# A change to a kernel

A Trainium2 kernel in raw Bass. Each change is traced through the code before it is run; then its result is given, and at the end why.

## The kernel

This version passes the check below. Parts that the changes do not touch are left out, as marked.

~~~python
from contextlib import ExitStack
import numpy as np
import concourse.bass as bass
from concourse import mybir
F32 = mybir.dt.float32
F16 = mybir.dt.float16
BF16 = mybir.dt.bfloat16
I32 = mybir.dt.int32
U32 = mybir.dt.uint32
ALU = mybir.AluOpType
ACT = mybir.ActivationFunctionType
AX = mybir.AxisListType.X
PE, DVE, ACTE, POOL = (mybir.EngineType.PE, mybir.EngineType.DVE, mybir.EngineType.Activation,
                       mybir.EngineType.Pool)
ds = bass.ds
P = 128
N, F, H = 6250, 32, 64
# ... lines 18 to 35 stand in the diff
NQ = -(-NT // P)
NCOL = max(NQ, 4)
GSLOT = 16
GT = P // GSLOT
HI = N // 64 + 1
PAD_NODE = HI * 64 - 1
NCK = -(-(-(-(E + GSLOT * N) // GSLOT)) // (2 * P)) * 2
NTS = NCK * CH
# ... lines 44 to 47 left out
RANKS = NSB * BLOCK_E
NPAIRS = NCK // 2
# ... lines 50 to 56 stand in the diff
assert (STEPS - EARLY) // DEEP == NCK // DEEP and NCK % DEEP == 0
FAR = 6.5e7
ROWS, COLS = HI + NA, 64 + ND1
assert ROWS <= P
# ... lines 61 to 72 left out
    def __init__(self, eng, sem, base=0, turns=None):
        self.eng, self.sem, self.base, self.n, self.turns = eng, sem, base, 0, turns
    def add(self, ins):
        ins.then_inc(self.sem, 1)
        self.n += 1
# ... lines 78 to 81 left out
    def do(self, ins):
        self.add(ins)
        self.wait()
def load_values(nc, engine, ap, most):
    _, values = nc.values_load_multi_w_load_instructions(
        ap, engines=(engine,), min_val=0, max_val=most,
        skip_runtime_bounds_check_because="the tables are clamped where they are made")
    return values
# ... lines 90 to 111 left out
def program(nc, x, src, dst, attr, wt, stn1_w, stn1_b, stn2_w, stn2_b, stn3_w, stn3_b, stn4_w,
            stn4_b, conv_w, conv_b, W1, b1, W2, b2, W3, b3, W4, b4, out):
    root = ExitStack()
    with root:
        g = Program(nc=nc)
        def sb(name, shape, dt=F32, ctx=root):
            return ctx.enter_context(nc.sbuf_tensor(name, shape, dt))
        used = []
        def sem(name):
            used.append(nc.alloc_semaphore(name=name))
            return used[-1]
# ... lines 123 to 128 left out
        g.sb, g.sem = sb, sem
        g.spare = sb("spare", [1, 2 * DEEP])
        def open_sent(pool, sent, at=0):
# ... lines 132 to 135 left out
        g.ranked = nc.dram_tensor("edges_by_rank", (RANKS + GSLOT, ROW_W), F32).ap()
        g.dst_idx = nc.dram_tensor("dst_by_rank", (NSB, P, CH), U32).ap()
        g.near_ranked = nc.dram_tensor("near_by_rank", (RANKS, H + F), F32).ap()
        g.local_rows = nc.dram_tensor("local_rows", (2, NQ * P, P), F16).ap()
# ... lines 140 to 146 stand in the diff
        g.h1_rows = nc.dram_tensor("h1_rows", (NBLK * P, H + F), F32).ap()
        g.near_h = nc.dram_tensor("near_h", (P * NTS, F), F32).ap()
        g.dst_rows = nc.dram_tensor("dst_rows", (NTS, P), F16).ap()
        g.t_rows = nc.dram_tensor("t_rows", (NBLK * P, 4), F32).ap()
        g.iota = sb("iota", [P, DST_SB], I32)
        g.iota16 = sb("iota16", [P, DST_SB], F16)
        g.iotaf = sb("iotaf", [P, DST_SB])
        g.nodecol_i = sb("nodecol_i", [P, NCOL], I32)
        g.nodecol = sb("nodecol", [P, NCOL])
        g.ident = sb("ident", [P, P])
        g.before = sb("before", [P, P], F16)
# ... lines 158 to 172 left out
        g.edges = sb("slot_edges", [P, NTS + 2 * CH, ROW_W], F32)
# ... lines 174 to 188 left out
            end_first_layer(g, c1, conv_b)
        recycle()
# ... lines 191 to 197 stand in the diff
                second_layer(g, c1, W1, b1, W2, b2, W3, b3, W4, b4, out)
def sort_edges(g, c, x, src, dst, attr, wt):
    nc, sem = g.nc, g.sem
    sb = lambda n, s, d=F32: g.sb(n, s, d, c)
# ... lines 202 to 209 left out
    acc = c.enter_context(nc.psum_tensor("acc_s", [P, 2, 512], F32))
    ptr = c.enter_context(nc.psum_tensor("ptr_s", [P, 2, 512], F32))
    pg = c.enter_context(nc.psum_tensor("pg_s", [P, 2, 2, 512], F32))
    HALF = STEP // 2
# ... lines 214 to 216 left out
        for hot, first, n, of in ((hot_row, 0, HI, hi16), (hot_row, HI, NA, sa16), (hot_col, 0, 64, lo),
                                  (hot_col, 64, ND1, sd16)):
# ... lines 219 to 223 left out
        for q, (bank, at) in enumerate(cells):
# ... lines 225 to 229 left out
    src_i, dst_i, tmp_i = (sbl(n, [P, ET], I32) for n in ("src_i", "dst_i", "tmp_i"))
# ... lines 231 to 238 left out
    s_hot, s_free, s_cells, s_rows = sem("s_hot_sa"), sem("s_hot_sa_free"), sem("s_cells"), sem("s_row_of_edge")
# ... lines 240 to 242 left out
    with nc.Block() as block:
        @block.sync
        def _(sp):
# ... lines 246 to 252 left out
            for buf, rows, done in ((attr_in[:, :, :], attr, s_attr), (wt_in[:, :].unsqueeze(2), wt, s_wt)):
                sp.dma_start(buf[0:FULL_E],
                             rows[0:FULL_E * ET, :].rearrange("(p t) k -> p t k", p=FULL_E)).then_inc(done, 16)
                if REST_E:
                    sp.dma_start(buf[FULL_E:FULL_E + 1, 0:REST_E],
                                 rows[FULL_E * ET:E, :].unsqueeze(0)).then_inc(done, 16)
# ... lines 259 to 276 left out
        def _(pool):
            pool.iota(g.iota[:, :], [[1, DST_SB]], 0, 0).then_inc(s_id, 1)
# ... lines 279 to 289 left out
            pool.tensor_copy(row_of[:, :, 3], dst_i[:, :]).then_inc(s_rows, 1)
        @block.scalar
        def _(act):
            act.wait_ge(s_wt, PARTS * 16)
            act.activation(edge[:, :, 2], wt_in[:, :], ACT.Copy).then_inc(s_copied, 1)
        @block.vector
# ... lines 296 to 302 stand in the diff
            dve.sem_inc(s_zeroed, 1)
            dve.wait_ge(s_id, 2)
            st.add(dve.tensor_copy(g.iota16[:, :], g.iota[:, :]))
            st.add(dve.tensor_copy(g.nodecol[:, :], g.nodecol_i[:, :]))
# ... lines 307 to 337 left out
            with dve.Fori(0, STEPS // 2) as i:
                for half in range(2):
                    k = i * 2 + half
                    dve.wait_ge(s_free, k + 1)
                    bucket_cells(dve, k, half).then_inc(s_hot, 1)
        @block.tensor
        def _(pe):
# ... lines 345 to 349 left out
            with pe.Fori(0, STEPS // 2) as i:
                for half in range(2):
                    pe.wait_ge(s_hot, i * 2 + half + 1)
                    count_up(pe, half).then_inc(s_free, 1)
    tab = ExitStack()
    sbt = lambda n, s, d=F32: g.sb(n, s, d, tab)
# ... lines 356 to 360 left out
    first = sbt("first_group", [HI, 64])
    first_u = sbt("first_group_u", [HI, 64], U32)
    cum_e, first_e, info = sbt("cum_edges", [HI, 64]), sbt("first_rank", [HI, 64]), sbt("info_s", [HI, 64, INFO_W])
    higher = sbt("higher", [HI, 3])
    tot_b, start_b = sbt("tot_b", [NA, STEP, ND1]), sbt("start_b", [NA, STEP, COLS])
    tot_all, start_all = sbt("tot_all", [ROWS, STEP, ND1]), sbt("start_all", [HI, STEP, COLS])
    tiles, tiles_i = sbt("bucket_tiles", [NA, ND]), sbt("bucket_tiles_i", [NA, ND], I32)
# ... lines 368 to 374 stand in the diff
    s_deg, s_scat, s_tick0, s_put = sem("s_degrees"), sem("s_group_node_sent"), sem("s_pool_turns_sb"), sem("s_degrees_put")
    s_init, s_ends, s_ends_in, s_tab, s_tab_in = (sem(n) for n in ("s_starts_in", "s_bucket_ends", "s_bucket_ends_in",
# ... lines 377 to 379 left out
    with nc.Block() as block:
# ... lines 381 to 393 left out
        def _(dve):
# ... lines 395 to 454 left out
            for q in range(NQ):
                st.add(dve.tensor_scalar(hit[:, 0:NBUCK], ends[:, :], g.nodecol[:, q:q + 1], None,
                                         ALU.is_le, ALU.add, accum_out=count_b[:, q:q + 1]))
                st.do(dve.tensor_scalar(hit[:, NBUCK:NBUCK + NA], ends[:, ND - 1:NBUCK:ND], g.nodecol[:, q:q + 1],
# ... lines 459 to 467 stand in the diff
            for m in range(2 * NTR):
                n = min(P, ET - m // 2 * P)
                act.wait_ge(s_tr, m + 1)
                if m >= 4:
                    act.wait_ge(s_out[m % 4], m // 4 * 16)
                act.activation(rows16[0:n, m % 4, :], ptr[0:n, m % 2, 0:P], ACT.Copy).then_inc(s_tr16, 1)
            act.wait_ge(s_var, 1)
            act.activation(g.std[:, :], g.var[:, :], ACT.Sqrt).then_inc(s_std, 1)
# ... lines 476 to 499 left out
        def _(sp):
# ... lines 501 to 504 left out
            sp.dma_start(g.bucket_ends.rearrange("(a d) -> a d", d=ND), cum_b[:, :]).then_inc(s_ends_in, 16)
# ... lines 506 to 512 left out
                             rows16[0:n, m % 4, :]).then_inc(s_out[m % 4], 16)
            for m in range(4):
# ... lines 515 to 521 stand in the diff
            sp.wait_ge(s_nodes, 32)
    tab.close()
    loads.close()
    idx_b = sb("bucket_idx", [P, ET], U32)
    rows = sb("hi_rows_in", [P, 2, 2, STEP * P], F16)
    rows_both, turned = sb("rows_both", [P, 2, STEP * P], F16), sb("hot_turned", [P, 2, STEP * P])
    same, same_b = sb("same_hi", [P, 2, STEP, P], F16), sb("same_a", [P, 2, STEP, P], F16)
    table = sb("start_table", [P, 2, 2, HALF * COLS])
# ... lines 530 to 535 left out
    s_row, s_row_free = [sem(f"s_hi_rows{h}") for h in range(2)], sem("s_hi_rows_free")
    s_turned = sem("s_hots_turned")
    s_hots, s_table, s_cnt, s_gat = (sem(n) for n in ("s_hots_s", "s_start_table", "s_counted", "s_places"))
    s_chosen, s_idx, s_idx_b = sem("s_chosen"), sem("s_slot_idx"), sem("s_bucket_idx")
    s_stage, s_sent = sem("s_slot_stage"), [sem(f"s_slots_sent{r}") for r in range(DEEP)]
    s_dve3, s_tick, s_idx_out = sem("s_dve_sc"), sem("s_pool_turns_sc"), sem("s_bucket_idx_out")
    LOOP = STEPS // DEEP
# ... lines 543 to 548 left out
    with nc.Block() as block:
        @block.sync
        def _(sp):
            sp.dma_start(g.h1_rows.rearrange("(b p) f -> p b f", p=P)[:, :, H:H + F], g.h[:, :, :]).then_inc(s_h_put, 16)
            with sp.Fori(0, STEPS // 2) as i:
                for half in range(2):
                    k = i * 2 + half
                    sp.wait_ge(s_row_free, k + 1)
                    for kind in range(2):
                        sp.dma_start(rows[:, half, kind, :],
                                     g.hi_rows[kind:kind + 1, ds(k * STEP, STEP), :].rearrange("o t e -> o (t e)")
                                     .to_broadcast([P, STEP * P])).then_inc(s_row[half], 16)
# ... lines 561 to 569 left out
        def _(dve):
# ... lines 571 to 615 left out
            def step(i, r, follows):
# ... lines 617 to 674 left out
    nc, sem = g.nc, g.sem
    sb = lambda n, s, d=F32: g.sb(n, s, d, c)
    blocks = [(b * P, min(P, NCK - b * P)) for b in range(-(-NCK // P))]
# ... lines 678 to 681 left out
    highest, earlier = sb("highest", [1, INFO_W, NB * P]), sb("earlier", [1, INFO_W, COL])
# ... lines 683 to 697 left out
        def _(sp):
            for b, (c0, n) in enumerate(blocks):
                sp.dma_start(info_in[0:n, b, :, :].rearrange("c j w -> c (j w)"),
                             g.group_info[c0 * P:(c0 + n) * P, :].rearrange("(c j) w -> c (j w)", j=P)).then_inc(s_in, 16)
            with nc.allow_non_contiguous_dma(reason="one value for a node"):
                sp.dma_start(g.rdeg[:, :], g.degrees.rearrange("(b p) o -> p (b o)", p=P)).then_inc(s_in, 16)
# ... lines 704 to 839 left out
        sb = lambda n, s, d=F32: g.sb(f"{tag}_{n}", s, d, c)
        self.rows, self.idx = sb("send_rows", [P, DEEP, STEP, EDGE_W]), sb("send_idx", [P, DEEP, STEP], U32)
        self.s_in = [g.sem(f"s_{tag}_send_rows_in{r}") for r in range(DEEP)]
        self.s_sent = [g.sem(f"s_{tag}_edges_sent{r}") for r in range(DEEP)]
        self.s_tick = g.sem(f"s_{tag}_pool_turns_send")
# ... lines 845 to 847 left out
    (block,) = load_values(g.nc, DVE, g.base[0:1, ds(k, 1)], NBLK - 2)
    at = total[:, :, :].rearrange("p b f -> p (b f)")[:, ds(block * width, 2 * width)]
    return dve.tensor_tensor(at, at, part, ALU.add)
def first_conv(g, c, stn1_w, stn1_b):
    nc, sem = g.nc, g.sem
    sb = lambda n, s, d=F32: g.sb(n, s, d, c)
# ... lines 854 to 868 left out
    low = sbl("member_low", [P, 32])
    sums = sbl("group_sums", [P, 2, H])
    hot = sbl("node_hot", [P, 2, 2 * P])
# ... lines 872 to 876 left out
    s_basis, s_prod, s_planes, s_weighed = (sem(n) for n in (
        "s_basis", "s_group_products", "s_group_planes", "s_groups_weighed"))
    s_out, s_hot, s_node, s_added = (sem(n) for n in ("s_group_sums_out", "s_node_hot", "s_node_sums", "s_nodes_added"))
    s_pe_turn = sem("s_pe_turns_weigh")
    LOOP = NCK // 2
    def all_chunks(eng, chunk):
        for half in range(2):
# ... lines 884 to 979 left out
                def node_hot(k, half):
                    dve.wait_ge(s_node, k + 1)
                    dve.tensor_scalar(hot[:, half, :], g.iotaf[:, 0:2 * P], g.node_in[:, ds(k, 1)], None,
                                      ALU.is_equal).then_inc(s_hot, 1)
                def add(k, half):
                    dve.wait_ge(s_node, k + 3)
                    dve.wait_ge(s_added, k + 1)
                    add_nodes(dve, g, pn[:, half, 0:2 * H], total, k, H).then_inc(s_added, 1)
# ... lines 988 to 1080 left out
                def chunk(i, half, made, left):
                    k = i * 2 + half
                    if left >= 1 or half == 0:
                        products(k + 1, 1 - half)
                    weigh(k, half)
                    if made >= 1:
                        node_sums(k - 1, 1 - half, made >= 2)
# ... lines 1088 to 1092 left out
    dst_i, part_i, low = sb("slot_dst", [P, NTS], I32), sb("slot_dst_part", [P, NTS], I32), sb("slot_dst_low", [P, NTS])
    rows16 = sb("rows16_dst", [P, 4, P], F16)
    s_low, s_turn, s_turn16, s_out_rows = sem("s_dst_low"), sem("s_dst_turned"), sem("s_dst_rows16"), [
        sem(f"s_dst_rows_out{n}") for n in range(4)]
# ... lines 1097 to 1102 left out
            def _(pe):
                pe.wait_ge(s_low, 1)
                for m in range(NTR):
                    n = min(P, NTS - m * P)
                    if m >= 2:
                        pe.wait_ge(s_turn16, m - 1)
                    pe.transpose(pd[0:n, m % 2, 0:P], low[:, m * P:m * P + n], g.ident[:, :]).then_inc(s_turn, 1)
            @block.scalar
            def _(act):
                act.wait_ge(s_min, 1)
                act.activation(e1[:, :, :], e1[:, :, :], ACT.Exp).then_inc(s_exp, 1)
                for m in range(NTR):
                    n = min(P, NTS - m * P)
                    act.wait_ge(s_turn, m + 1)
                    if m >= 4:
                        act.wait_ge(s_out_rows[m % 4], m // 4 * 16)
                    act.activation(rows16[0:n, m % 4, :], pd[0:n, m % 2, 0:P], ACT.Copy).then_inc(s_turn16, 1)
# ... lines 1120 to 1148 left out
def second_conv(g, c, w_dram):
    nc, sem = g.nc, g.sem
    sb = lambda n, s, d=F32: g.sb(f"c2_{n}", s, d, c)
# ... lines 1152 to 1154 left out
    HALF = CH // 2
    ROUNDS, TR = 4, CH // 4
    LOOP = NCK // 2
# ... lines 1158 to 1162 left out
    side, real = sb("side", [P, 2]), sb("real", [P, HALF, 2])
# ... lines 1164 to 1172 left out
    TURNS = EARLY // DEEP
    READY = NSB // 2
    hot = sb("node_hot", [P, 2 * P])
# ... lines 1176 to 1178 left out
    s_idx, s_tick, s_pe_turn = [sm(f"idx{b}") for b in range(2)], sm("turns"), sm("pe_turns")
    s_basis, s_outer, s_kept, s_used = sm("basis"), sm("outer"), sm("outer_kept"), sm("outer_used")
    s_turned, s_fold, s_y = sm("out_turned"), sm("out_folded"), sm("y")
    s_hot, s_node, s_added = sm("node_hot"), sm("node_sums"), sm("nodes_added")
    pa = c.enter_context(nc.psum_tensor("c2_pa", [P, 4, 512], F32))
    py = c.enter_context(nc.psum_tensor("c2_py", [P, 512], F32))
# ... lines 1185 to 1190 left out
        for half in range(2):
# ... lines 1192 to 1195 left out
        for half in range(2):
# ... lines 1197 to 1339 left out
            def add(k):
                dve.wait_ge(s_node, k + 1)
                dve.wait_ge(s_added, k + 1)
                add_nodes(dve, g, pn[:, 0:2 * width], total, k, width).then_inc(s_added, 1)
# ... lines 1344 to 1447 left out
    nc, sem = g.nc, g.sem
    sb = lambda n, s, d=F32: g.sb(n, s, d, c)
# ... lines 1450 to 1455 left out
            def _(sp):
                sp.dma_start(b2v[:, :], stn2_b.rearrange("(o f) -> o f", o=1).to_broadcast([P, H])).then_inc(s_b, 16)
# ... lines 1458 to 1469 left out
            def _(act):
                act.wait_ge(s_min, 1)
                act.activation(e2[:, :, :], e2[:, :, :], ACT.Exp).then_inc(s_exp, 1)
# ... lines 1473 to 1476 left out
    t, rest = sb("t", [P, NBLK, 4]), sb("t_rest", [P, 2, HB, 3])
# ... lines 1478 to 1486 left out
            def _(sp):
                with nc.allow_non_contiguous_dma(reason="a bias column"):
                    sp.dma_start(b3[:, :], stn3_b.rearrange("(f o) -> f o", o=1)).then_inc(s_w, 16)
                sp.dma_start(w3[:, :], stn3_w).then_inc(s_w, 16)
                sp.dma_start(w4[:, :], stn4_w).then_inc(s_w, 16)
                sp.dma_start(b4[:, :], stn4_b.rearrange("(o f) -> o f", o=1).to_broadcast([P, 3])).then_inc(s_w, 16)
                sp.wait_ge(s_ht, 1)
                sp.dma_start(g.t_rows.rearrange("(b p) w -> p b w", p=P), t[:, :, :]).then_inc(s_put, 16)
                sp.wait_ge(s_put, 16)
# ... lines 1496 to 1549 left out
def third_conv(g, c, x, w_dram):
    nc, sem = g.nc, g.sem
    sb = lambda n, s, d=F32: g.sb(f"c3_{n}", s, d, c)
    sm = lambda n: sem(f"s_c3_{n}")
    KP = P // F
    HALF = CH // 2
    ROUNDS, TR = 4, CH // 4
    LOOP = NCK // 2
# ... lines 1558 to 1565 left out
    side, real = sb("side", [P, 2]), sb("real", [P, HALF, 2])
# ... lines 1567 to 1571 left out
    hot = sb("node_hot", [P, 2 * P])
    own_idx = sb("own_idx", [P, DEEP], U32)
    own, own_wide, own_pos = sb("own_shift", [P, 2, 4]), sb("own_wide", [P, CH, 3]), sb("own_pos", [P, CH, 3])
    in_tile, of_group = sb("in_tile", [P, CH]), sb("of_group", [P, P])
    rows = sb("dst_rows_in", [P, 2, CH * P], F16)
# ... lines 1577 to 1581 left out
    s_back, s_row, s_own = ([sm(f"{n}{h}") for h in range(2)] for n in ("near_in", "dst_rows", "own_shifts_sent"))
    s_own_idx = sm("own_idx")
    s_tick, s_pe_turn = sm("turns"), sm("pe_turns")
    s_basis, s_outer, s_kept, s_used = sm("basis"), sm("outer"), sm("outer_kept"), sm("outer_used")
    s_turned, s_fold, s_y = sm("out_turned"), sm("out_folded"), sm("y")
    s_hot, s_node, s_added = sm("node_hot"), sm("node_sums"), sm("nodes_added")
# ... lines 1588 to 1591 left out
    py = c.enter_context(nc.psum_tensor("c3_py", [P, 512], F32))
# ... lines 1593 to 1600 left out
        for half in range(2):
# ... lines 1602 to 1610 left out
    with nc.Block() as block:
# ... lines 1612 to 1756 left out
            def add(k):
                dve.wait_ge(s_node, k + 1)
                dve.wait_ge(s_added, k + 1)
                add_nodes(dve, g, pn, total, k, F).then_inc(s_added, 1)
# ... lines 1761 to 1847 left out
        def _(pe):
# ... lines 1849 to 1910 left out
            def chunk(i, half, first, left):
# ... lines 1912 to 1934 left out
    nc, sem = g.nc, g.sem
    sb = lambda n, s, d=F32: g.sb(n, s, d, c)
# ... lines 1937 to 1941 left out
        def _(sp):
            sp.dma_start(bv[:, :], conv_b.rearrange("(o f) -> o f", o=1).to_broadcast([P, F])).then_inc(s_b, 16)
# ... lines 1944 to 1957 left out
        def _(act):
            act.wait_ge(s_var, 1)
            act.activation(g.std[:, :], g.var[:, :], ACT.Sqrt).then_inc(s_std, 1)
def bucket_rows(g, c):
    nc, sem = g.nc, g.sem
    rows16 = g.sb("rows16", [P, 2, P], F16, c)
    rest = g.sb("h_rest", [P, NBLK, F], F32, c)
    ptr = c.enter_context(nc.psum_tensor("ptr", [P, 2, 512], F32))
    s_edges, s_tr, s_tr16, s_rows_out = sem("s_edges_b"), sem("s_transposed"), sem("s_rows16"), sem("s_rows_out")
    s_dve, s_table = sem("s_dve_parts"), sem("s_tile_blocks_read")
# ... lines 1968 to 1974 stand in the diff
                n = min(P, NT - q * P)
                sp.wait_ge(s_tr16, m + 1)
                sp.dma_start(g.local_rows[kind, q * P:q * P + n, :], rows16[0:n, m % 2, :]).then_inc(s_rows_out, 16)
                sp.wait_ge(s_rows_out, (m + 1) * 16)
            sp.wait_ge(s_table, 16)
        @block.vector
        def _(dve):
            st = Steps(dve, s_dve)
            split_parts(dve, st, [g.hparts[:, :, k, :] for k in range(3)], g.h[:, :, :], rest[:, :, :])
        @block.scalar
        def _(act):
            for m in range(2 * NQ):
                n = min(P, NT - m // 2 * P)
                act.wait_ge(s_tr, m + 1)
                if m >= 2:
                    act.wait_ge(s_rows_out, (m - 1) * 16)
                act.activation(rows16[0:n, m % 2, :], ptr[0:n, m % 2, 0:P], ACT.Copy).then_inc(s_tr16, 1)
        @block.tensor
        def _(pe):
            pe.wait_ge(s_edges, 16)
            for m in range(2 * NQ):
                q, kind = m // 2, m % 2
                n = min(P, NT - q * P)
                if m >= 2:
                    pe.wait_ge(s_tr16, m - 1)
                pe.transpose(ptr[0:n, m % 2, 0:P], g.edges[:, q * P:q * P + n, kind], g.ident[:, :]).then_inc(s_tr, 1)
# ... lines 2001 to 2004 left out
    st.do(dve.scalar_tensor_tensor(z, z, 0.0, e, ALU.max, ALU.add))
# ... lines 2006 to 2017 stand in the diff
    s_w = sem("s_mlp_w")
    W_LOADS = sum(copies + P // F for _, _, _, copies in layers)
# ... lines 2020 to 2147 stand in the diff
                def equal(half, j, squares):
# ... lines 2149 to 2256 stand in the diff
        with nc.Block() as block:
            @block.vector
            def _(dve):
                dve.memset(cat[:, NBS:NBLK, F:2 * F], 0.0)
                dve.tensor_copy(cat[:, :, 0:F], acc[:, MI:MO].rearrange("p (b f) -> p b f", f=F))
                dve.tensor_copy(cat[:, 0:NBS, F:2 * F], acc[:, MO:MO + NBS * F].rearrange("p (b f) -> p b f", f=F))
                dve.tensor_copy(cat[:, :, 2 * F:3 * F], g.h[:, :, :]).then_inc(s_cat, 1)
                dve.wait_ge(s_cat, 1)
    NG = NBLK // 4
    STACK = P // F
# ... lines 2267 to 2278 left out
    with nc.Block() as block:
        @block.sync
        def _(sp):
            stores = 0
            for s in range(SUPERS):
                sp.wait_ge(s_res, s + 1)
                first, end = s * 4 * STACK, min((s + 1) * 4 * STACK, FULL_BLK)
                if first < end:
                    sp.dma_start(out[first * P:end * P, :].rearrange("(b p) f -> p b f", p=P),
                                 res[:, first:end, :]).then_inc(s_out, 16)
# ... lines 2289 to 2350 left out
        def _(dve):
            def add_up(s):
                dve.wait_ge(s_back, s + 1)
                first, n = s * 4 * STACK, stacked(s)
                blocks = slice(first, first + 4 * n)
                as_rows = lambda t: t[:, blocks, :].rearrange("p (r b) f -> p r b f", b=4)
                dve.tensor_tensor(as_rows(res), as_rows(g.x),
                                  pb[:, s % 2, :].rearrange("p (b r f) -> p r b f", b=4, f=F)[:, 0:n, :, :],
                                  ALU.add).then_inc(s_res, 1)
# ... lines 2360 to 2385 left out
~~~

## The check

Each version is built for the chip and then run in the instruction-level simulator with its race detector on. The run must end, and the outputs must be finite and agree with the reference within bounds. A version can fail by a data race, a semaphore race, a deadlock, NaN or inf, wrong values, a read of memory that it has not written, or a refusal by the build. The simulator fills memory that was never written with NaN and refuses most reads of bytes that still belong to an earlier tile. The race detector takes semaphore waits and drains, with what follows from them, as order. Queue order serves between TensorE's matmuls and transposes, except in the row-tile case below; on another engine it does not order a compute instruction's write after an earlier compute instruction's read, whatever the distance. It also counts as data races, when nothing orders them, two engines on one PSUM bank and 32-partition quadrant, reads included; two matmuls from different row tiles of one tiling mode into one bank and quadrant; and two Pool instructions in which different Q7 cores both read or both write the same 16 partitions, the cores being counted from each operand's start partition. A wait on an engine's compute instruction covers its earlier compute instructions. Most reads of SBUF or PSUM bytes last written under another tensor's name are refused, padding included.

## Change 1, to the kernel above

~~~diff
--- before.py
+++ after.py
@@ -18,18 +18,17 @@
 E = 200000
 ET = -(-E // (P * 32)) * 32
 FULL_E, REST_E = E // ET, E % ET
-SRC_SB, DST_SB = 256, 512
-SRC_SHIFT, DST_SHIFT = 8, 9
+SRC_SB, DST_SB = 256, 256
+SRC_SHIFT, DST_SHIFT = 8, 8
 NA, ND = -(-N // SRC_SB), -(-N // DST_SB)
 NBUCK = NA * ND
-NBLK = ND * DST_SB // P
+NBLK = -(-ND * DST_SB // (4 * P)) * 4
 FULL_BLK, REST = N // P, N % P
 KS, K3 = 5, 125
 CH = 16
 def chunks_for(buckets):
     tiles = (E + (P - 1) * buckets) // P
-    step = 2 * CH
-    return -(-tiles // step) * 2
+    return -(-tiles // CH)
 NCHK_B = chunks_for(NBUCK)
 NT = NCHK_B * CH
 EDGE_W = 3
@@ -50,7 +49,7 @@
 BLANK_E = RANKS + GSLOT - E
 STEP = 8
 DEEP = 4
-ND1 = ND + 1
+ND1 = NBLK * P // DST_SB + 1
 HB = NBLK // 2
 STEPS = ET // STEP
 EARLY = STEPS // DEEP // 4 * DEEP
@@ -140,7 +139,7 @@
         g.edge_rows = nc.dram_tensor("edge_rows", (P * ET, EDGE_W), F32).ap()
         g.edge_idx = nc.dram_tensor("edge_idx", (P * ET,), U32).ap()
         g.bucket_ends = nc.dram_tensor("bucket_ends", (NBUCK,), F32).ap()
-        g.tab_b = nc.dram_tensor("tab_b", (NQ * P,), I32).ap()
+        g.tab_b = nc.dram_tensor("tab_b", (NQ * P, 2), I32).ap()
         g.hi_rows = nc.dram_tensor("hi_rows", (2, ET, P), F16).ap()
         g.degrees = nc.dram_tensor("degrees", (NBLK * P, 1), F32).ap()
         g.group_info = nc.dram_tensor("group_info", (NCK * P, INFO_W), F32).ap()
@@ -191,7 +190,7 @@
         with ExitStack() as c:
             g.hparts = sb("hparts", [P, NBLK, 3, F], BF16, c)
             g.edges = sb("edges", [P, NT, EDGE_W], F32, c)
-            g.table_b = sb("table_b", [1, NQ * P], I32, c)
+            g.table_b = sb("table_b", [1, NQ * P, 2], I32, c)
             with ExitStack() as c1:
                 bucket_rows(g, c1)
             with ExitStack() as c1:
@@ -296,7 +295,7 @@
         def _(dve):
             st = Steps(dve, s_dve)
             st.add(dve.memset(src_i[:, :], PAD_NODE))
-            st.add(dve.memset(dst_i[:, :], ND * DST_SB))
+            st.add(dve.memset(dst_i[:, :], NBLK * P))
             st.add(dve.memset(attr_in[:, :, :], 0.0))
             st.add(dve.memset(wt_in[:, :], 0.0))
             st.do(dve.memset(g.x[:, :, :], 0.0))
@@ -368,7 +367,7 @@
     cum_b = sbt("row_ends", [NA, ND])
     ends, hit = sbt("all_ends", [P, NBUCK]), sbt("past_end", [P, NBUCK + NA])
     count_b, count_a = sbt("count_b", [P, NQ]), sbt("count_a", [P, NQ])
-    block_of = sbt("block_of_tile", [P, NQ], I32)
+    block_of = sbt("block_of_tile", [P, NQ, 2], I32)
     ln = NormBuffers(mean=g.mean, var=g.var, std=g.std, sq=sbt("ln_sq", [P, NBLK, F]))
     s_dve2, s_node, s_tot, s_pre, s_first = (sem(n) for n in ("s_dve_sb", "s_node_i", "s_row_totals", "s_row_starts",
                                                               "s_first_group"))
@@ -459,9 +458,10 @@
                                         None, ALU.is_le, ALU.add, accum_out=count_a[:, q:q + 1]))
             st.add(dve.tensor_scalar(count_b[:, :], count_b[:, :], float(NBUCK - 1), None, ALU.min))
             st.do(dve.tensor_scalar(count_a[:, :], count_a[:, :], float(NA - 1), None, ALU.min))
-            st.do(dve.scalar_tensor_tensor(count_b[:, :], count_a[:, :], float(16 - ND), count_b[:, :],
+            st.do(dve.scalar_tensor_tensor(count_b[:, :], count_a[:, :], float(-ND), count_b[:, :],
                                            ALU.mult, ALU.add))
-            st.do(dve.tensor_copy(block_of[:, :], count_b[:, :]))
+            st.add(dve.tensor_scalar(block_of[:, :, 0], count_b[:, :], float(DST_SB // P * F), None, ALU.mult))
+            st.do(dve.tensor_scalar(block_of[:, :, 1], count_a[:, :], float(SRC_SB // P * F), None, ALU.mult))
             dve.sem_inc(s_tab, 1)
         @block.scalar
         def _(act):
@@ -515,7 +515,7 @@
                 sp.wait_ge(s_out[m], -(-(2 * NTR - m) // 4) * 16)
             sp.wait_ge(s_tab, 1)
             with nc.allow_non_contiguous_dma(reason="small tables"):
-                sp.dma_start(g.tab_b.rearrange("(q p) -> p q", p=P), block_of[:, :]).then_inc(s_tab_in, 16)
+                sp.dma_start(g.tab_b.rearrange("(q p) k -> p q k", p=P), block_of[:, :, :]).then_inc(s_tab_in, 16)
             sp.wait_ge(s_tab_in, 16)
             sp.wait_ge(s_put, 16)
             sp.wait_ge(s_edge_out, 16)
@@ -1968,7 +1968,7 @@
     with nc.Block() as block:
         @block.sync
         def _(sp):
-            sp.dma_start(g.table_b[0:1, :], g.tab_b.rearrange("(o n) -> o n", o=1)).then_inc(s_table, 16)
+            sp.dma_start(g.table_b[0:1, :, :], g.tab_b.unsqueeze(0)).then_inc(s_table, 16)
             sp.dma_start(g.edges[:, :, :], g.edges_b.rearrange("(p t) w -> p t w", p=P)).then_inc(s_edges, 16)
             for m in range(2 * NQ):
                 q, kind = m // 2, m % 2
@@ -2006,12 +2006,15 @@
 def second_layer(g, c, W1, b1, W2, b2, W3, b3, W4, b4, out):
     nc, sem = g.nc, g.sem
     sb = lambda n, s, d=F32: g.sb(n, s, d, c)
-    NJD, NJS = DST_SB // P, SRC_SB // P
+    NJ = DST_SB // P
+    assert SRC_SB == DST_SB
     SH = CH // 2
-    LOOP = NT // SH // 2
-    NBS = NA * NJS
-    G = 4
-    AHEAD = 3
+    NC = NT // SH
+    TURNS = NC // 2
+    NBS = NA * NJ
+    Q = SH // 2
+    WIDE = NJ * F
+    assert NC % 2 == 0
     layers = [(W1, b1, 3 * F, 1), (W2, b2, F, P // F), (W3, b3, F, P // F), (W4, b4, F, P // F)]
     ws = [sb(f"mlp_w{n}", [k * copies, F]) for n, (_, _, k, copies) in enumerate(layers)]
     bs = [sb(f"mlp_b{n}", [P, 1]) for n in range(4)]
@@ -2020,128 +2023,110 @@
     with ExitStack() as c_ps:
         bufs = ExitStack()
         sb1 = lambda n, s, d=F32: g.sb(n, s, d, bufs)
-        NG_CH, NPAIR = SH // G, SH // 2
-        assert NJS == NG_CH and NJD == NPAIR
         rows = sb1("rows3", [P, 2, 2, SH * P], F16)
-        hot_d = sb1("hot_d3", [P, 2, NJD, SH * P], BF16)
-        hot_s = sb1("hot_s3", [P, 2, NJS, SH * P], BF16)
-        hot_e = sb1("hot_e3", [P, 2, G, DST_SB + SRC_SB], BF16)
-        got = sb1("got3", [P, 2, G, 2 * F])
-        prod, rest = sb1("msg3", [P, 2, G, 2 * F]), sb1("msg_rest3", [P, 2, G, 2 * F])
-        low = sb1("msg_low3", [P, 2, G, 2 * F], BF16)
+        hot_d = sb1("hot_d3", [P, 2, NJ, SH * P], BF16)
+        hot_s = sb1("hot_s3", [P, 2, NJ, SH * P], BF16)
+        hot_e = sb1("hot_e3", [P, 2, SH, 2, DST_SB], BF16)
+        prod, rest = sb1("msg3", [P, 2, SH, 2 * F]), sb1("msg_rest3", [P, 2, SH, 2 * F])
+        low = sb1("msg_low3", [P, 2, SH, 2 * F], BF16)
         upper = lambda t: t.bitcast(BF16).rearrange("p b g (f h) -> p b g f h", h=2)[:, :, :, :, 1]
         acc = c_ps.enter_context(nc.psum_tensor("acc_mi_mo", [P, 7 * 512], F32))
-        own_d = sb1("own_d3", [P, 2, G, NJD * 3 * F], BF16)
-        own_s = sb1("own_s3", [P, 2, G, NJS * 3 * F], BF16)
-        minus = sb1("minus_node3", [P, NJS])
-        s_own, s_own_d = sem("s_own_s_blocks3"), [sem(f"s_own_d_blocks3{b}") for b in range(2)]
-        s_minus, s_square, s_hot_s = sem("s_minus_node3"), sem("s_square3"), sem("s_hot_s3")
+        own_d = sb1("own_d3", [P, 2, SH, NJ * 3 * F], BF16)
+        own_s = sb1("own_s3", [P, 2, SH, NJ * 3 * F], BF16)
+        minus = sb1("minus_node3", [P, NJ])
         pg = c_ps.enter_context(nc.psum_tensor("pg3", [P, 512], F32))
+        assert SH * 2 * F == 512
         hparts = g.hparts[:, :, :, :].rearrange("p b k f -> p (b k f)")
-        MI = P
-        MO = MI + NBLK * F
-        s_row, s_row_free = [sem(f"s_rows3{h}") for h in range(2)], sem("s_rows3_free")
-        s_hot, s_gat, s_read = sem("s_hot3"), sem("s_gathered3"), sem("s_gathered3_read")
-        s_hote, s_used = sem("s_hot_e3"), sem("s_msg3_used")
-        s_prod, s_rest = sem("s_msg3_times_weight"), sem("s_msg3_rest")
-        s_low, s_tick = sem("s_msg3_low"), sem("s_pool_turns3")
+        MI, MO = 0, NBLK * F
+        s_row = [sem(f"s_rows3{h}") for h in range(2)]
+        s_minus, s_square, s_source = sem("s_minus_node3"), sem("s_square3"), sem("s_source_hots_and_blocks3")
+        s_hot, s_own_d = sem("s_target_hots3"), [sem(f"s_target_blocks3{h}") for h in range(2)]
+        s_gat, s_read, s_used = sem("s_gathered3"), sem("s_gathered3_read"), sem("s_msg3_used")
+        s_prod, s_rest, s_low = sem("s_msg3_times_weight"), sem("s_msg3_rest"), sem("s_hot_e_and_msg3_parts")
         with nc.Block() as block:
             @block.sync
             def _(sp):
-                def bring_rows(k, half):
+                def bring_rows(i, half):
                     for kind in range(2):
                         sp.dma_start(rows[:, half, kind, :],
-                                     g.local_rows[kind:kind + 1, ds(k * SH, SH), :].rearrange("o t e -> o (t e)")
-                                     .to_broadcast([P, SH * P])).then_inc(s_row[half], 16)
-                def bring_blocks(n, b):
-                    both = load_values(nc, mybir.EngineType.SP, g.table_b[0:1, ds(n * G, G)], NA * 16 - 1)
-                    for q in range(G):
-                        d = nc.s_assert_within(both[q] & 15, min_val=0, max_val=ND - 1,
-                                               skip_runtime_bounds_check_because="the table's blocks are clamped")
-                        sp.dma_start(own_d[:, b, q, :],
-                                     hparts[:, ds(d * (NJD * 3 * F), NJD * 3 * F)]).then_inc(s_own_d[b], 16)
-                def two_chunks(i, more):
-                    for half in range(2):
-                        k = i * 2 + half
-                        if more:
-                            sp.wait_ge(s_row_free, k + 1)
-                            sp.wait_ge(s_hot_s, k + 1)
-                            bring_rows(k + 2, half)
-                        for gr in range(NG_CH):
-                            n = k * NG_CH + gr
-                            if more or half == 0 or gr < NG_CH - 1:
-                                sp.wait_ge(s_gat, n * 2 + 2)
-                                bring_blocks(n + 1, 1 - gr % 2)
+                                     g.local_rows[kind:kind + 1, ds(i * (2 * SH) + half * SH, SH), :]
+                                     .rearrange("o t e -> o (t e)").to_broadcast([P, SH * P])).then_inc(s_row[half], 16)
+                def bring_blocks(i, half):
+                    cols = load_values(nc, mybir.EngineType.SP, g.table_b[0:1, ds(i * (2 * SH) + half * SH, SH), 0],
+                                       (ND - 1) * WIDE)
+                    for q in range(SH):
+                        sp.dma_start(own_d[:, half, q, :],
+                                     hparts[:, ds(cols[q] * 3, 3 * WIDE)]).then_inc(s_own_d[half], 16)
                 for half in range(2):
-                    bring_rows(half, half)
-                bring_blocks(0, 0)
+                    bring_rows(0, half)
+                    bring_blocks(0, half)
                 for n, (w, b, k, copies) in enumerate(layers):
                     for r in range(copies):
                         sp.dma_start(ws[n][r * k:(r + 1) * k, :], w).then_inc(s_w, 16)
                     with nc.allow_non_contiguous_dma(reason="a bias column"):
                         for r in range(P // F):
                             sp.dma_start(bs[n][r * F:(r + 1) * F, :], b.rearrange("(f o) -> f o", o=1)).then_inc(s_w, 16)
-                with sp.Fori(0, LOOP - 1) as i:
-                    two_chunks(i, True)
-                two_chunks(LOOP - 1, False)
+                with sp.Fori(0, TURNS - 1) as i:
+                    for half in range(2):
+                        sp.wait_ge(s_hot, i * 2 + (half + 1))
+                        sp.wait_ge(s_source, i * 2 + (half + 1))
+                        bring_rows(i + 1, half)
+                        sp.wait_ge(s_gat, i * 4 + (half + 1) * 2)
+                        bring_blocks(i + 1, half)
             @block.vector
             def _(dve):
-                dve.tensor_scalar(minus[:, :], g.nodecol[:, 0:NJS], -1.0, None, ALU.mult).then_inc(s_minus, 1)
-                dve.sem_inc(s_prod, 2)
-                def node_hot(half, n):
-                    return dve.tensor_scalar(hot_d[:, half, n, :], rows[:, half, 1, :], g.nodecol[:, n:n + 1],
+                dve.tensor_scalar(minus[:, :], g.nodecol[:, 0:NJ], -1.0, None, ALU.mult).then_inc(s_minus, 1)
+                def node_hot(half, j):
+                    return dve.tensor_scalar(hot_d[:, half, j, :], rows[:, half, 1, :], g.nodecol[:, j:j + 1],
                                              None, ALU.is_equal)
+                def edge_hots(i, half, q):
+                    for side, column in ((0, 1), (1, 0)):
+                        dve.tensor_scalar(hot_e[:, half, q, side, :], g.iota16[:, :],
+                                          g.edges[:, ds(i * (2 * SH) + (half * SH + q), 1), column:column + 1]
+                                          .rearrange("p a b -> p (a b)"), None, ALU.is_equal)
+                def times_weight(i, half, h):
+                    dve.wait_ge(s_gat, i * 4 + (half * 2 + h + 1))
+                    dve.tensor_tensor(prod[:, half, h * Q:(h + 1) * Q, :],
+                                      pg[:, h * Q * 2 * F:(h + 1) * Q * 2 * F].rearrange("p (t f) -> p t f", t=Q),
+                                      g.edges[:, ds(i * (2 * SH) + (half * SH + h * Q), Q), 2].unsqueeze(2)
+                                      .to_broadcast([P, Q, 2 * F]), ALU.mult).then_inc(s_read, 1)
+                def split_rest(i, half):
+                    dve.wait_ge(s_read, i * 4 + (half * 2 + 2))
+                    dve.tensor_tensor(rest[:, half, :, :], prod[:, half, :, :], upper(prod)[:, half, :, :],
+                                      ALU.subtract).then_inc(s_rest, 1)
+                def split_low(i, half):
+                    dve.wait_ge(s_rest, i * 2 + (half + 1))
+                    dve.tensor_tensor(low[:, half, :, :], rest[:, half, :, :], upper(rest)[:, half, :, :],
+                                      ALU.subtract).then_inc(s_low, 1)
+                def chunk(i, half, first, follows):
+                    if not first:
+                        dve.wait_ge(s_used, i * 2 + (half - 1))
+                    times_weight(i, half, 0)
+                    for q in range(6):
+                        edge_hots(i, half, q)
+                    if follows:
+                        dve.wait_ge(s_row[1 - half], i * 32 + (half + 1) * 32)
+                        for j in range(NJ):
+                            hot = node_hot(1 - half, j)
+                        hot.then_inc(s_hot, 1)
+                    times_weight(i, half, 1)
+                    edge_hots(i, half, 6)
+                    split_rest(i, half)
+                    edge_hots(i, half, 7)
+                    split_low(i, half)
                 dve.wait_ge(s_row[0], 32)
-                for n in range(NJD):
-                    last = node_hot(0, n)
-                last.then_inc(s_hot, 1)
-                dve.wait_ge(s_hot, 1)
-                dve.sem_inc(s_row_free, 1)
-                def two_chunks(i, more):
-                    for half in range(2):
-                        k = i * 2 + half
-                        follows = half == 0 or more
-                        if follows:
-                            dve.wait_ge(s_row[1 - half], (i + 1 + half) * 32)
-                            dve.wait_ge(s_gat, k * NPAIR + 2)
-                        for pair in range(NPAIR):
-                            gr = pair // 2
-                            n = k * NG_CH + gr
-                            if follows and pair < NPAIR - 1:
-                                for m in ((0, 1), (2,), (3,))[pair]:
-                                    last = node_hot(1 - half, m)
-                                if pair == NPAIR - 2:
-                                    last.then_inc(s_hot, 1)
-                            dve.wait_ge(s_gat, k * NPAIR + pair + 3)
-                            if pair % 2 == 0:
-                                dve.wait_ge(s_prod, n + 1)
-                            dve.tensor_reduce(got[:, gr % 2, pair % 2 * 2:pair % 2 * 2 + 2, :]
-                                              .rearrange("p t (s f) -> p (t s) f", s=2),
-                                              pg[:, 0:12 * F].rearrange("p (t k f) -> p t f k", k=3, f=F),
-                                              AX, ALU.add).then_inc(s_read, 1)
-                            if pair % 2 == 0:
-                                dve.wait_ge(s_used, n + 1)
-                            for q in range(pair % 2 * 2, pair % 2 * 2 + 2):
-                                t = k * SH + gr * G + q
-                                dve.tensor_scalar(hot_e[:, gr % 2, q, 0:DST_SB], g.iota16[:, :],
-                                                  g.edges[:, ds(t, 1), 1:2].rearrange("p a b -> p (a b)"), None, ALU.is_equal)
-                                last = dve.tensor_scalar(hot_e[:, gr % 2, q, DST_SB:], g.iota16[:, 0:SRC_SB],
-                                                         g.edges[:, ds(t, 1), 0:1].rearrange("p a b -> p (a b)"), None, ALU.is_equal)
-                            last.then_inc(s_hote, 1)
-                        if follows:
-                            dve.wait_ge(s_hot, k + 2)
-                            dve.sem_inc(s_row_free, 1)
-                with dve.Fori(0, LOOP - 1) as i:
-                    two_chunks(i, True)
-                two_chunks(LOOP - 1, False)
+                for j in range(NJ):
+                    hot = node_hot(0, j)
+                hot.then_inc(s_hot, 1)
+                chunk(0, 0, True, True)
+                chunk(0, 1, True, True)
+                with dve.Fori(1, TURNS - 1) as i:
+                    chunk(i, 0, False, True)
+                    chunk(i, 1, False, True)
+                chunk(TURNS - 1, 0, False, True)
+                chunk(TURNS - 1, 1, False, False)
             @block.scalar
             def _(act):
-                def take_blocks(n, b):
-                    both = load_values(nc, ACTE, g.table_b[0:1, ds(n * G, G)], NA * 16 - 1)
-                    for q in range(G):
-                        a = both[q] >> 4
-                        last = act.activation(own_s[:, b, q, :], hparts[:, ds(a * (NJS * 3 * F), NJS * 3 * F)], ACT.Copy)
-                    last.then_inc(s_own, 1)
                 def square(half, j):
                     act.activation(hot_s[:, half, j, :], rows[:, half, 0, :], ACT.Square,
                                    bias=minus[:, j:j + 1]).then_inc(s_square, 1)
@@ -2149,108 +2134,75 @@
                     act.wait_ge(s_square, squares)
                     return act.activation(hot_s[:, half, j, :], hot_s[:, half, j, :], ACT.Relu, bias=g.onecol[:, :],
                                           scale=-1.0)
-                def two_chunks(i, more):
+                def sources(i, half):
+                    cols = load_values(nc, ACTE, g.table_b[0:1, ds(i * (2 * SH) + half * SH, SH), 1], (NA - 1) * WIDE)
+                    for j in range(NJ):
+                        square(half, j)
+                        for q in range(j * SH // NJ, (j + 1) * SH // NJ):
+                            act.activation(own_s[:, half, q, :], hparts[:, ds(cols[q] * 3, 3 * WIDE)], ACT.Copy)
+                        last = equal(half, j, i * (2 * NJ) + (half * NJ + j + 1))
+                    last.then_inc(s_source, 1)
+                act.wait_ge(s_minus, 1)
+                for half in range(2):
+                    act.wait_ge(s_row[half], 32)
+                    sources(0, half)
+                with act.Fori(1, TURNS) as i:
                     for half in range(2):
-                        follows = half == 0 or more
-                        for gr in range(NG_CH):
-                            n = i * (2 * NG_CH) + (half * NG_CH + gr)
-                            b = gr % 2
-                            act.wait_ge(s_gat, n * 2 + 2)
-                            if follows:
-                                act.wait_ge(s_row[1 - half], (i + 1 + half) * 32)
-                                square(1 - half, gr)
-                            take_blocks(n + 1, 1 - b)
-                            if follows:
-                                last = equal(1 - half, gr, n + (NG_CH + 1))
-                        if follows:
-                            last.then_inc(s_hot_s, 1)
-                act.wait_ge(s_minus, 1)
-                act.wait_ge(s_row[0], 32)
-                for j in range(NJS):
-                    square(0, j)
-                    last = equal(0, j, j + 1)
-                last.then_inc(s_hot_s, 1)
-                take_blocks(0, 0)
-                with act.Fori(0, LOOP - 1) as i:
-                    two_chunks(i, True)
-                two_chunks(LOOP - 1, False)
-            @block.gpsimd
-            def _(pool):
-                with pool.Fori(0, LOOP) as i:
-                    for half in range(2):
-                        for gr in range(NG_CH):
-                            n = i * (2 * NG_CH) + (half * NG_CH + gr)
-                            b = gr % 2
-                            pool.wait_ge(s_read, n * 2 + 3)
-                            pool.wait_ge(s_used, n + 1)
-                            pool.sem_inc(s_tick, 1)
-                            pool.tensor_tensor(prod[:, b, :, :], got[:, b, :, :],
-                                               g.edges[:, ds(i * (2 * SH) + (half * SH + gr * G), G), 2].unsqueeze(2)
-                                               .to_broadcast([P, G, 2 * F]), ALU.mult).then_inc(s_prod, 1)
-                            pool.wait_ge(s_prod, n + 3)
-                            pool.sem_inc(s_tick, 1)
-                            pool.tensor_tensor(rest[:, b, :, :], prod[:, b, :, :], upper(prod)[:, b, :, :],
-                                               ALU.subtract).then_inc(s_rest, 1)
-                            pool.wait_ge(s_rest, n + 1)
-                            pool.sem_inc(s_tick, 1)
-                            pool.tensor_tensor(low[:, b, :, :], rest[:, b, :, :], upper(rest)[:, b, :, :],
-                                               ALU.subtract).then_inc(s_low, 1)
+                        act.wait_ge(s_row[half], i * 32 + 32)
+                        act.wait_ge(s_gat, i * 4 + (half - 1) * 2)
+                        sources(i, half)
             @block.tensor
             def _(pe):
                 for b in range(7):
                     pe.matmul(acc[:, b * 512:(b + 1) * 512], g.ident[:, :], g.zero512[:, :], start=True, stop=True)
-                pe.sem_inc(s_used, 2)
-                pe.sem_inc(s_read, 1)
-                pe.sem_inc(s_gat, 2)
-                def gather(i, m):
-                    half, pair = m // NPAIR % 2, m % NPAIR
-                    if pair == 0:
-                        pe.wait_ge(s_hot, i * 2 + (m // NPAIR + 1))
-                        pe.wait_ge(s_hot_s, i * 2 + (m // NPAIR + 1))
-                    if m % 2 == 0:
-                        pe.wait_ge(s_own, i * (2 * NG_CH) + (m // 2 + 1))
-                        pe.wait_ge(s_own_d[m // 2 % 2], i * (NG_CH * 64) + (m // 4 + 1) * 64)
-                    pe.wait_ge(s_read, i * (2 * NPAIR) + (m + 1))
-                    for q in range(2):
-                        e = slice((pair * 2 + q) * P, (pair * 2 + q + 1) * P)
-                        for side, hot, nj, own in ((0, hot_s, NJS, own_s), (1, hot_d, NJD, own_d)):
-                            at = (q * 2 + side) * 3 * F
-                            for j in range(nj):
-                                last = pe.matmul(pg[:, at:at + 3 * F], hot[:, half, j, e],
-                                                 own[:, m // 2 % 2, m % 2 * 2 + q, j * 3 * F:(j + 1) * 3 * F],
-                                                 start=(j == 0), stop=(j == nj - 1))
+                def ready(i, half):
+                    pe.wait_ge(s_hot, i * 2 + (half + 1))
+                    pe.wait_ge(s_source, i * 2 + (half + 1))
+                    pe.wait_ge(s_own_d[half], i * (SH * 16) + SH * 16)
+                def gather(i, half, h, waits):
+                    if waits:
+                        pe.wait_ge(s_read, i * 4 + (half * 2 + h - 1))
+                    for q in range(h * Q, (h + 1) * Q):
+                        for side, hot, own in ((0, hot_s, own_s), (1, hot_d, own_d)):
+                            at = (q * 2 + side) * F
+                            for n in range(NJ * 3):
+                                last = pe.matmul(pg[:, at:at + F], hot[:, half, n // 3, q * P:(q + 1) * P],
+                                                 own[:, half, q, n * F:(n + 1) * F],
+                                                 start=(n == 0), stop=(n == NJ * 3 - 1))
                     last.then_inc(s_gat, 1)
-                def add_up(i, m, both):
-                    pair = m % NPAIR
-                    b = pair // 2 % 2
-                    pe.wait_ge(s_hote, i * (2 * NPAIR) + (m + 1))
-                    if m % 2 == 0:
-                        pe.wait_ge(s_low, i * (2 * NG_CH) + (m // 2 + 1))
-                    for p in range(2):
-                        a, d = both[pair % 4 * 2 + p] >> 4, both[pair % 4 * 2 + p] & 15
-                        q = pair % 2 * 2 + p
-                        for side, nj, sb0, col, hot0 in ((0, NJD, d, MI, 0), (1, NJS, a, MO, DST_SB)):
-                            for j in range(nj):
+                def blocks_of(i, half):
+                    return load_values(nc, PE, g.table_b[0:1, ds(i * (2 * SH) + half * SH, SH), :]
+                                       .rearrange("o t k -> o (t k)"), max(ND, NA) * WIDE - WIDE)
+                def add_up(i, half, h, cols):
+                    for q in range(h * Q, (h + 1) * Q):
+                        for side, col in ((0, MI), (1, MO)):
+                            for j in range(NJ):
                                 for part in (upper(prod), upper(rest), low):
-                                    last = pe.matmul(
-                                        acc[:, ds(sb0 * (nj * F) + (j * F + col), F)],
-                                        hot_e[:, b, q, hot0 + j * P:hot0 + (j + 1) * P],
-                                        part[:, b, q, side * F:(side + 1) * F],
-                                        start=False, stop=True, skip_group_check=True)
-                    if m % 2:
+                                    last = pe.matmul(acc[:, ds(cols[q * 2 + side] + (col + j * F), F)],
+                                                     hot_e[:, half, q, side, j * P:(j + 1) * P],
+                                                     part[:, half, q, side * F:(side + 1) * F],
+                                                     start=False, stop=True, skip_group_check=True)
+                    if h:
                         last.then_inc(s_used, 1)
-                def two_chunks(i, more):
-                    for m in range(2 * NPAIR):
-                        if m + AHEAD < 2 * NPAIR or more:
-                            gather(i, m + AHEAD)
-                        if m % 4 == 0:
-                            both = load_values(nc, PE, g.table_b[0:1, ds(i * (2 * SH) + 2 * m, 8)], NA * 16 - 1)
-                        add_up(i, m, both)
-                for m in range(AHEAD):
-                    gather(0, m)
-                with pe.Fori(0, LOOP - 1) as i:
-                    two_chunks(i, True)
-                two_chunks(LOOP - 1, False)
+                def chunk(i, half, last):
+                    ready(i, half)
+                    cols = blocks_of(last, 1 - half)
+                    for h in range(2):
+                        gather(i, half, h, True)
+                        if h == 0:
+                            pe.wait_ge(s_low, i * 2 + half)
+                        add_up(last, 1 - half, h, cols)
+                ready(0, 0)
+                for h in range(2):
+                    gather(0, 0, h, False)
+                chunk(0, 1, 0)
+                with pe.Fori(1, TURNS) as i:
+                    chunk(i, 0, i - 1)
+                    chunk(i, 1, i)
+                cols = blocks_of(TURNS - 1, 1)
+                pe.wait_ge(s_low, NC)
+                for h in range(2):
+                    add_up(TURNS - 1, 1, h, cols)
         bufs.close()
         cat = sb("cat", [P, NBLK, 3 * F])
         s_cat = sem("s_cat")
~~~

### Trace

1. Hunks in order.
 - Constants: DST_SB 256 and DST_SHIFT 8, NBLK rounded up to a multiple of four, `chunks_for` no longer rounds to even pairs.
 - `ND1` becomes `NBLK * P // DST_SB + 1`.
 - `tab_b` and `table_b` gain a last dim of 2.
 - The padding value of `dst_i` becomes `NBLK * P`.
 - `block_of` is [P, NQ, 2] and holds two scaled columns; its store and its reload follow.
 - `second_layer`: new sizes; buffers `hot_d`, `hot_s`, `hot_e`, `prod`, `rest`, `low`, `own_d`, `own_s`; `got` and the Pool block removed; MI = 0; new semaphores; all five engine streams rewritten around the single `pg` and the 7-bank `acc`.

2. Sizes. ET = 49*32 = 1568. NA = ND = 25, NBUCK = 625. NBLK = ceil(6400/512)*4 = 52, as before (13*512/128 = 52). `tiles` = (200000 + 127*625)//128 = 2182, NCHK_B = 137, NT = 2192, NQ = 18 with a last group of 16 tiles. ND1 = 6656/256 + 1 = 27, and the padding 6656 >> 8 = 26 falls in the last column. HI = 98, so ROWS = 123 and the assert on P holds. `start_table` holds HALF*COLS = 4*91 = 364 per part, below 512. NC = 274, which is even, and TURNS = 137. How columns 25 and 26 are filled stands in lines left out.

3. Table. `count_b` becomes count_b - 25*count_a = d, then d*64 and a*64, at most 24*64 = 1536. The `st.add` copy and the `st.do` copy write different columns, and the wait of `st.do` covers both. `table_b` is loaded in `bucket_rows`, with `sp.wait_ge(s_table, 16)` before the block ends, so every later register load reads written bytes.

4. Bounds in `second_layer`. `hparts` is 52*96 = 4992 wide, and cols*3 + 192 is at most 4800. In `acc`, MO = 1664, and the largest end is 1536 + 1664 + 32 + 32 = 3264 of 3584. Offsets are multiples of 32, so no output crosses a bank. `acc` takes 7 banks and `pg` [P, 512] F32 takes the eighth, 2 KiB, exactly one bank. The buffers in `bufs` total about 62 KiB against roughly 60 KiB before, which is small growth; `table_b` grows from 7680 to 18432 bytes, and the full total cannot be formed from the printed lines.

5. Row and block DMAs. Can SP overwrite rows still in use? It waits `s_hot` and `s_source` at 2i+half+1, which mark the DVE and ACT reads of that chunk. For i = 0, half = 0 both are 1, and for i = 135, half = 1 both are 272. `bring_blocks` waits `s_gat` at 4i + 2(half+1), all gathers of the chunk. DVE waits `s_row[1-half]` at 32(i+1) for half 0 and 32(i+2) for half 1, the right turn in both. PE waits 128(i+1) on `s_own_d[half]`, the full count of eight DMAs per turn; the next turn is issued only after those gathers. This closes.

6. SBUF reuse. `hot_d[1-half]` was last read by the gather of chunk c-1. DVE has by then passed `times_weight(i, half, 0)`, which waits for gather 2c+1, later in the PE stream; the Trainium skill's TensorE page states that MATMULs start and complete in program order. `hot_e`, `prod`, `rest` and `low` are rewritten for chunk c after `s_used` reaches c-1, the add of chunk c-2; for i = 1, half = 0 that is 1. `hot_s` and `own_s` wait `s_gat` 4i+2(half-1), chunk c-2 gathered; at i = 1, half = 0 that is 2. The removed Pool semaphores have no waiter left.

7. Progress. PE gathers chunk 0 after `ready(0, 0)`. DVE chunk 0 then passes counts 1 and 2 of `s_gat`, raises `s_hot` to 2 and `s_low` to 1 without needing anything later. PE chunk 1 gathers with `s_read` at 1 and 2, and waits `s_low` at 1. DVE chunk 2 needs `s_used` 1, which that PE chunk gives. The last PE turn waits `s_low` at NC = 274, which DVE reaches. No cycle is found.

8. `pg` as a bank. Do the two halves h = 0 and h = 1 count as separate buffers? They are columns 0:256 and 256:512 of one 2 KiB bank on all 128 partitions. The Trainium skill's PSUM page says that two engines collide by bank and quadrant, disjoint columns included. Ordering per half is therefore not enough.

9. First trip. PE runs `for h in range(2): gather(0, 0, h, False)` with no wait between the halves. The first half's last matmul raises `s_gat` to 1. DVE chunk 0 waits `s_gat` at 0 + (0 + 0 + 1) = 1 and starts `times_weight` on `pg[:, 0:256]`. PE is meanwhile issuing the 4*2*6 = 48 matmuls of h = 1 into `pg[:, 256:512]`. Nothing holds them back: `waits` is False, and `ready(0, 0)` was passed already. DVE also has no wait for `s_gat` 2 before that read.

10. Could a later trip be ordered where the first is not? For chunk c, gather h = 1 waits `s_read` at 2c, the read of chunk c-1's second half, while DVE reads chunk c's first half once `s_gat` is 2c+1. Between gather 0 and gather 1 PE has only `s_low` at c and the adds, so this pair is unordered too. Likewise gather h = 0 of chunk c+1 waits `s_read` 2c+1 and `s_hot` c+2, and DVE raises both before `times_weight(i, half, 1)` reads columns 256:512. A middle trip (c = 10: `s_read` 21, `s_hot` 12) and the last transition (c = 272 to 273) show the same gap.

11. Contrast with the removed code. Its gather waited `s_read` at m+1 with one increment seeded, so m real reads came before gather m, and its reader waited pair+3 with two seeded, so gather m was complete. PE and DVE strictly alternated on the bank. The new waits let PE run one half ahead in the same bank, which that scheme prevented.

12. Weighing. Address bounds, SBUF reuse and progress close on the printed lines. Register pressure from the 16 values of `blocks_of` and the unseen ND1 columns remain open but show no fault. The `pg` conflict is certain to be unordered from chunk 0 onwards: a TensorE write beside a VectorE read in one bank and every quadrant. The forecast is a data race reported on the PSUM bank.

Verdict before the run: it fails with a data race (chance of passing: 4 in 100).

### Result

The version failed with a data race.

~~~text
PsumBankConflict: PSUM bank conflict (core 0): DVE READ(pg3) and the earlier PE WRITE(pg3) both use PSUM bank 7, partitions 0-31, and nothing orders them: the earlier instruction is PE instruction #62171 and engine DVE is only synchronized with PE instructions through #62146.
Prior Instruction I-10506 :  PE Matmult out=[dt.float32@pg3_set+384:[[512, 128], [1, 32]]] in=[dt.bfloat16@own_s3_set+1152:[[3072, 128], [1, 32]], dt.bfloat16@hot_s3_set+768:[[4096, 128], [1, 128]]] start_tensor_calc=True stop_tensor_calc=False tile_size=(128, 128) tile_position=(0, 0) 
Current Instruction I-9613 : DVE TensorTensor wait:S[s_gathered3]>=1 out=[dt.float32@msg3_set:[[1024, 128], [1, 256]]] in=[dt.float32@pg3_set:[[512, 128], [1, 256]], dt.float32@edges_set+2:[[6576, 128], [3, 4], [0, 64]]] op=AluOpType.mult  update:S[s_gathered3_read]++1
~~~

## Trying a fix

Steps 8 to 10 found it. DVE I-9613 reads `pg3` columns 0:256 knowing PE through #62146, the first half's end. PE #62171 is 25 later: column 384, source side of q = 6, `start=True`. Each gather must wait for every earlier read.

~~~diff
--- before.py
+++ after.py
@@ -2162,5 +2162,5 @@
                 def gather(i, half, h, waits):
                     if waits:
-                        pe.wait_ge(s_read, i * 4 + (half * 2 + h - 1))
+                        pe.wait_ge(s_read, i * 4 + (half * 2 + h))
                     for q in range(h * Q, (h + 1) * Q):
                         for side, hot, own in ((0, hot_s, own_s), (1, hot_d, own_d)):
@@ -2195,5 +2195,5 @@
                 ready(0, 0)
                 for h in range(2):
-                    gather(0, 0, h, False)
+                    gather(0, 0, h, h > 0)
                 chunk(0, 1, 0)
                 with pe.Fori(1, TURNS) as i:
~~~

Gather m now waits for m reads, and read m waits for m + 1 gathers, so PE and DVE alternate on the bank, chunk 0 included. The new risk is a deadlock: read 2c needs `s_used` c - 1, given by PE chunk c - 1, and no later gather, so no cycle appears. The `s_low` waits still lie behind finished reads. Wrong values or a race hidden behind this early stop remain possible, though the printed indices agree. Chance of passing: 86 in 100.

The patched version passed the check.

The run confirms that the two `s_read` waits suffice in the simulator, a run that was not made on a chip. The patch cures the fault: every gather waits for all earlier reads, in the first trip, the loop and the last transition alike. It gives up the overlap of `times_weight` on one half of `pg` with the gather of the next, which one bank cannot hold. The two hunks were not tested apart.

## Why change 1 failed

The deciding rule stands in the Trainium skill's PSUM page: TensorE and VectorE are kept apart by bank and quadrant, and disjoint columns of one bank do not help. Before the change, strict alternation on the bank protected these lines.

A chip would be harmed wherever the two overlap in time: that page reports `PSUM_COLLISION`, status 1004 and wrong read data for a TensorE write beside a VectorE read. This kernel was not run there.

The trace in hindsight. The forecast of the trace was right, by the real cause. Steps 8 and 9 decided it, step 10 rightly carried the gap to later chunks, and step 11 rightly named the old alternation.

Two slips do not touch the verdict. Step 1 speaks of five rewritten engine streams, but four were rewritten and Pool's was removed. Step 3 calls the two writes of `block_of` copies, but both are `tensor_scalar` multiplications; the `tensor_copy` was removed.

Step 2 left the filling of columns 25 and 26 to left-out lines, step 4 could not form the full space total, and step 12 left register pressure open. The patched version differs from the failing one only in the `s_read` waits, so its pass settles these doubts for the build and the simulator, along with progress under the stricter waits.

To carry over. When a change splits one PSUM bank into column halves so that two of TensorE, VectorE and ScalarE may overlap, check that every access of the one engine is ordered against every access of the other to the same bank and quadrant, whichever columns they touch, the first unlooped trip included. Here each gather must wait for every earlier read, and each read for every gather already let loose.
